# A change to a kernel

A Trainium2 kernel in raw Bass for eight cores. Each change is traced through the code before it is run; then its result is given, and at the end why.

## The inputs

From the reference program:

~~~python
kernel_name = 'mk_recurrent_d1_jaxref_r8_af2b8f'
~~~

The reference program's inputs, by name, type and shape, before any split over the cores:

~~~text
L0_attn_hidden_states: float32 [2, 512, 256]
L0_attn_Wq: float32 [256, 2048]
L0_attn_Wk: float32 [256, 2048]
L0_attn_Wv: float32 [256, 2048]
L0_attn_conv_q_w: float32 [2048, 4]
L0_attn_conv_k_w: float32 [2048, 4]
L0_attn_conv_v_w: float32 [2048, 4]
L0_attn_A_log: float32 [1, 1, 16, 1]
L0_attn_Wfa: float32 [256, 128]
L0_attn_Wfb: float32 [128, 2048]
L0_attn_dt_bias: float32 [2048]
L0_attn_Wb: float32 [256, 16]
L0_attn_Wga: float32 [256, 128]
L0_attn_Wgb: float32 [128, 2048]
L0_attn_o_norm_w: float32 [128]
L0_attn_Wo: float32 [2048, 256]
L0_ffn_gate_w: float32 [64, 256]
L0_ffn_gu_w: float32 [64, 128, 256]
L0_ffn_dp_w: float32 [64, 256, 64]
L0_ffn_sh_gate_w: float32 [64, 256]
L0_ffn_sh_up_w: float32 [64, 256]
L0_ffn_sh_down_w: float32 [256, 64]
L0_ffn_sh_gate1_w: float32 [1, 256]
~~~

## The kernel

This version passes the check below. Parts that the changes do not touch are left out, as marked.

~~~python
from contextlib import ExitStack
import numpy as np
import concourse.bass as bass
from concourse import mybir
F32 = mybir.dt.float32
U32 = mybir.dt.uint32
ACT = mybir.ActivationFunctionType
ALU = mybir.AluOpType
AX_X = mybir.AxisListType.X
CORES = 8
P = 128
BATCH, SEQ, HID = 2, 512, 256
HEADS, D = 16, 128
KT = HID // P
CH = 128
NC = SEQ // CH
HALF = CH // 2
LEV = 7
TILE = 32
TAIL = SEQ // (CORES // BATCH)
T0 = SEQ - TAIL
EXT = SEQ + TAIL
HEXT = EXT // 2
TAPS = 4
QW = TAIL + TAPS - 1
EXPERTS, INNER = 64, 64
PAIRS = EXPERTS // 2
PPU = PAIRS // HEADS
WPC = 8 * P + 3 * TAPS
NORM_EPS, LN_EPS = 1e-6, 1e-5
SMALL = 2.0 ** -7
NEG_BIG = -3.0e38
TOT_AT = [0] + [sum(EXT >> n for n in range(1, l)) for l in range(1, LEV + 1)]
NCONST = NC * P + P + 8 + 2 * HEADS + 1
assert TAIL == CH == P and PPU * HEADS == PAIRS
def build(nc, x_in, wproj, wout, wab, wrouter, wshared, wsh_down, wgu, wdown, consts_in, masks,
          beta_dram, route_dram, out):
    with ExitStack() as ctx:
        def sb(name, *shape, dt=F32):
            return ctx.enter_context(nc.sbuf_tensor(name, [shape[0], *shape[1:]], dt))
        def ps(name):
            return ctx.enter_context(nc.psum_tensor(name, [P, 512], F32))
        def sem(name):
            return ctx.enter_context(nc.semaphore(name))
        consts = sb("const_sb", P, NCONST)
        ident4 = consts[:, 0:NC * P]
        ident = consts[:, 0:P]
        ones = consts[:, NC * P:(NC + 1) * P]
        BI = (NC + 1) * P
# ... lines 50 to 68 left out
        def ring(name, n, cols, dt=F32):
            t = sb(name, P, n, cols, dt=dt)
            return lambda u: t[:, u % n, :]
        relz, ez, lz, hz = [ring(n, 2, SEQ) for n in ("relz", "ez", "lz", "hz")]
        small = ring("small", 2, SEQ)
        E = ring("E", 2, EXT)
# ... lines 75 to 79 left out
        tot = ring("tot", 3, EXT)
        Bt_all = sb("Bt", P, 2, LEV - 2, SEQ)
        Pt_all = sb("Pt", P, 3, TAIL)
        def Bt(u, l):
            return Bt_all[:, u % 2, l - 2, :]
        def Pt(u):
            return Pt_all[:, u % 3, :]
        Tt = ring("Tt", 3, SEQ)
        T = ring("T", 2, SEQ)
        W = ring("W", 2, SEQ)
# ... lines 90 to 93 left out
        R, U, S = [ring(n, 4, P) for n in ("R", "U", "S")]
        osq, ogw, orn, osc = [sb(n, P, TAIL) for n in ("osq", "ogw", "orn", "osc")]
        sg = ring("sg", 2, PPU * TAIL)
        FB = [ps("FB0"), ps("FB1"), ps("FB2")]
        LV = [ps("LV0"), ps("LV1")]
        IA, CHB, ACC = ps("IA"), ps("CHB"), ps("ACC")
        bank_w, bank_t = IA[:, 0:SEQ // 2], IA[:, SEQ // 2:SEQ]
        ch_r, ch_u, ch_s, ch_o = [CHB[:, n * P:(n + 1) * P] for n in range(4)]
        acc_f, acc_s = ACC[:, 0:HID], ACC[:, HID:2 * HID]
        steps = """project_g abs_z relu_z exp_z log_z square_z small_z poly_z select_z decay_z exp_g copy_e
# ... lines 104 to 107 left out
            inv_first diag_p turn_k copy_k
            out out_square out_gate out_norm out_log out_rsqrt out_scale out_project""".split()
        steps += [f"{n}{l}" for n in ("keys", "queries") for l in range(1, LEV + 1)]
        steps += [f"{n}{l}" for n in ("inv_w", "copy_w", "inv_t") for l in range(2, LEV)]
# ... lines 112 to 115 left out
        def series(name, parts):
            counted = sem(name)
            for n, part in enumerate(parts):
                done[f"{name}{part}"] = counted
                place[f"{name}{part}"] = (len(parts), n)
# ... lines 121 to 132 left out
        def after(eng, step, u):
            u = min(u, HEADS - 1)
            if u >= 0:
                per, n = place[step]
                eng.wait_ge(done[step], u * per + n + 1)
        d_x, d_const, d_mask, d_wab, d_pw = [sem(n) for n in ("d_x", "d_const", "d_mask", "d_wab", "d_pw")]
        d_beta, d_route, d_wbc, d_out = [sem(n) for n in ("d_beta", "d_route", "d_wbc", "d_out")]
        d_wp, d_bb, d_gu, d_dw, d_wo = [[sem(f"{n}{i}") for i in range(2)] for n in ("d_wp", "d_bb", "d_gu", "d_dw", "d_wo")]
        pro_v, pro_a, pro_p, pro_g = [sem(n) for n in ("pro_v", "pro_a", "pro_p", "pro_g")]
        end_v, end_a = sem("end_v"), sem("end_a")
        def loaded(eng, slots, u):
            eng.wait_ge(slots[u % 2], 16 * (u // 2 + 1))
        def run(step, u, *part):
            if 0 <= u < HEADS:
                step(u, *part)
        def halves(ap, s):
            return ap.rearrange("p (n two s) -> p n two s", two=2, s=s)
        def first(ap, s):
            return halves(ap, s)[:, :, 0, :]
        def second(ap, s):
            return halves(ap, s)[:, :, 1, :]
        def split(ap, s):
            return ap.rearrange("p (n s) -> p n s", s=s)
        def blocks(s):
            return [(2 * n * s, n * s) for n in range(HALF // s)]
        def chunk(ap, c):
            return ap[:, c * CH:(c + 1) * CH]
        def weight(u, n):
            return wpc[:, u % 2, n * P:(n + 1) * P]
        def tap_of(u, n, j):
            at = 8 * P + n * TAPS + j
            return wpc[:, u % 2, at:at + 1]
        def totals(u, l):
            if l == 0:
                return E(u)
            return tot(u)[:, TOT_AT[l]:TOT_AT[l] + (EXT >> l)]
# ... lines 169 to 179 left out
        sh_silu = xn[0:INNER, 1, 128:256]
        sh_hidden = pro[0:INNER, 0:TAIL]
        beta_sb = xn[0:HEADS, 2:4, :].rearrange("p a b -> p (a b)")
        stat = pro[:, 1192:1280]
        neg_mean, var, rstd = [stat[:, NC * n:NC * (n + 1)] for n in range(3)]
        top8, rsum, shg = stat[:, 16:24], stat[:, 24:25], stat[:, 25:26]
        sqx = Bt_all[:, 0, 0:2, :].rearrange("p a b -> p (a b)").rearrange("p (c h) -> p c h", c=NC)
        block = ctx.enter_context(nc.Block())
        @block.sync
        def _(sp):
            sp.dma_start(xw[:, :, :], x_in.rearrange("(t p) h -> p t h", p=P)).then_inc(d_x, 16)
            sp.dma_start(consts[:, :], consts_in).then_inc(d_const, 16)
            sp.dma_start(wab_sb, wab).then_inc(d_wab, 16)
            def load_projections(u):
                for step in ("project_g", "project_k", "project_v", "project_q", "conv_k3", "conv_v3", "conv_q3"):
                    after(sp, step, u - 2)
                sp.dma_start(wpc[:, u % 2, :], wproj[u * P:(u + 1) * P, :]).then_inc(d_wp[u % 2], 16)
            def load_beta(u):
                after(sp, "beta_k", u - 2)
                sp.dma_start(bb[:, u % 2, :], beta_dram[u:u + 1, :].to_broadcast([P, SEQ])).then_inc(d_bb[u % 2], 16)
            def load_gate_up(u):
                after(sp, "expert_up", u - 2)
                after(sp, "expert_gate", u - 2)
                sp.dma_start(gu[:, u % 2, :, :, :, :].rearrange("p a k g c -> p (a k g c)"),
                             wgu[u * P:(u + 1) * P, :]).then_inc(d_gu[u % 2], 16)
            def load_down(u):
                after(sp, "expert_down", u - 2)
                sp.dma_start(dw[:, u % 2, :, :].rearrange("p a h -> p (a h)"),
                             wdown[u * P:(u + 1) * P, :]).then_inc(d_dw[u % 2], 16)
            def load_out(u):
                after(sp, "out_project", u - 2)
                sp.dma_start(wo[:, u % 2, :], wout[u * P:(u + 1) * P, :]).then_inc(d_wo[u % 2], 16)
            load_projections(0)
            sp.dma_start(wsh_sb, wshared).then_inc(d_pw, 16)
            sp.dma_start(wr_sb, wrouter).then_inc(d_pw, 16)
            sp.dma_start(wsd_sb, wsh_down).then_inc(d_pw, 16)
            load_gate_up(0)
            sp.dma_start(mask[:, :, :], masks).then_inc(d_mask, 16)
            load_projections(1)
            load_down(0)
            sp.wait_ge(pro_a, PA_ROUTE)
            sp.dma_start(route_dram, route_t).then_inc(d_route, 16)
            sp.wait_ge(pro_a, PA_BETA)
            sp.dma_start(beta_dram, beta_sb).then_inc(d_beta, 16)
            sp.wait_ge(d_beta, 16)
            load_beta(0)
            sp.wait_ge(d_route, 16)
            for e in range(2):
                sp.dma_start(wbc[e * INNER:(e + 1) * INNER, :, :],
                             route_dram.rearrange("(n e) t -> e n t", e=2)[e:e + 1].to_broadcast([INNER, PAIRS, TAIL]))\
                    .then_inc(d_wbc, 16)
            load_beta(1)
            load_gate_up(1)
            load_down(1)
            load_out(0)
            load_out(1)
            for i in range(2, HEADS + 3):
                if 2 <= i < HEADS:
                    load_projections(i)
                if 2 <= i - 2 < HEADS:
                    load_down(i - 2)
                if 2 <= i - 1 < HEADS:
                    load_beta(i - 1)
                if 2 <= i < HEADS:
                    load_gate_up(i)
                if 2 <= i - 3 < HEADS:
                    load_out(i - 3)
            sp.wait_ge(end_v, END_OUT)
            sp.dma_start(out, xn[:, 3, :]).then_inc(d_out, 16)
            sp.wait_ge(d_out, 16)
        @block.tensor
        def _(pe):
            mm = pe.matmul
            def project_g(u):
                loaded(pe, d_wp, u)
                after(pe, "log_k", u - 1)
                mm(FB[0][:, :], weight(u, 6), fa[:, :], start=True, stop=True).then_inc(done["project_g"], 1)
            def project_k(u, k):
                if k == 0:
                    loaded(pe, d_wp, u)
                    after(pe, "log_q", u - 1)
                m = mm(FB[1][:, :], weight(u, 2 + k), xT[:, k, :], start=k == 0, stop=k == KT - 1)
                if k == KT - 1:
                    m.then_inc(done["project_k"], 1)
            def project_v(u, k):
                if k == 0:
                    loaded(pe, d_wp, u)
                    after(pe, "conv_q3", u - 1)
                m = mm(FB[2][:, :], weight(u, 4 + k), xT[:, k, :], start=k == 0, stop=k == KT - 1)
                if k == KT - 1:
                    m.then_inc(done["project_v"], 1)
            def project_q(u):
                loaded(pe, d_wp, u)
                after(pe, "copy_v", u - 1)
                after(pe, "conv_v3", u)
                for k in range(KT):
                    mm(FB[2][:, 0:QW], weight(u, k), xT[:, k, SEQ - QW:SEQ], start=k == 0, stop=k == KT - 1)
                mm(FB[2][:, 2 * P:2 * P + TAIL], weight(u, 7), ga[:, :], start=True, stop=True)\
                    .then_inc(done["project_q"], 1)
            def norm_k(u):
                after(pe, "square_k", u)
                after(pe, "expert_hidden", u)
                mm(FB[0][:, :], ones, sq_k(u), start=True, stop=True).then_inc(done["norm_k"], 1)
            def norm_q(u):
                after(pe, "square_q", u)
                after(pe, "conv_k3", u)
                mm(FB[1][:, 0:TAIL], ones, sq_q(u), start=True, stop=True).then_inc(done["norm_q"], 1)
            def level(u, l):
                s = 1 << l
                bank = LV[(0, 1, 0, 0, 0, 0, 1)[l]]
                if l == 0:
                    after(pe, "pair", u)
                elif l == 1:
                    after(pe, "fold", u)
                    after(pe, "fold_copy", u)
                else:
                    after(pe, f"keys{l}", u)
                    after(pe, f"queries{l}", u)
                if l == 0:
                    after(pe, "keep5", u - 1)
                elif l == 1:
                    after(pe, "keep6", u - 1)
                elif l == 2:
                    after(pe, "keep0", u)
                    after(pe, "inv_first", u)
                    after(pe, "diag_p", u)
                    after(pe, "fold_mul1", u)
                elif l == 3:
                    after(pe, "keep2", u)
                elif l == 4:
                    after(pe, "keep3", u)
                elif l == 5:
                    after(pe, "keep4", u)
                elif l == 6:
                    after(pe, "keep1", u)
                    after(pe, "inv1", u)
                if l == 0:
                    mm(bank[:, 0:HEXT + TAIL], ones, pairs(u), start=True, stop=True).then_inc(done["level0"], 1)
                    return
                if l == 1:
                    for c in range(NC):
                        mm(bank[:, c * HALF:(c + 1) * HALF], chunk(Kf(u), c), Qf(u)[:, c * HALF:(c + 1) * HALF],
                           start=True, stop=True)
                    mm(split(bank[:, SEQ // 2:HEXT], s), Ks(u)[:, T0:SEQ], second(KpQ(u)[:, SEQ:EXT], s),
                       start=True, stop=True).then_inc(done["level1"], 1)
                    return
                for c in range(NC):
                    n = 1 if c < NC - 1 else 2
                    to = split(bank[:, c * HALF:(c + n) * HALF], s)
                    q = second(KpQ(u)[:, c * CH:(c + n) * CH], s)
                    if s < TILE:
                        m = mm(to, chunk(Ks(u), c), q, start=True, stop=True)
                        continue
                    for b, (at, _) in enumerate(blocks(s)):
                        m = mm(to[at:at + s, b::HALF // s, :], chunk(Ks(u), c)[:, at:at + s], q[:, b::HALF // s, :],
                               start=True, stop=True)
                m.then_inc(done[f"level{l}"], 1)
            def turn_half(u):
                after(pe, f"inv{LEV - 2}", u)
                after(pe, "copy_k", u)
                half = slice(0, HALF)
                for c in range(NC):
                    m = pe.transpose(chunk(FB[0], c)[half, half], chunk(Tt(u), c)[half, half], ident[half, half])
                m.then_inc(done["turn_half"], 1)
            def inv_w(u, l):
                s = 1 << l
                after(pe, f"keep{l}", u)
                after(pe, f"turn_t{l - 1}" if l < LEV - 1 else "copy_half", u)
                if l == 2:
                    after(pe, "inv6", u - 1)
                elif l == 3:
                    after(pe, "inv2", u)
                elif l == 4:
                    after(pe, "inv3", u)
                elif l == 5:
                    after(pe, "inv4", u)
                elif l == 6:
                    after(pe, "inv5", u)
                for c in range(NC):
                    if s < TILE:
                        m = mm(split(bank_w[:, c * HALF:(c + 1) * HALF], s), chunk(Bt(u, l), c),
                               first(chunk(T(u), c), s), start=True, stop=True)
                        continue
                    for at, to in blocks(s):
                        fst, snd = slice(at, at + s), slice(at + s, at + 2 * s)
                        m = mm(bank_w[snd, c * HALF + to:c * HALF + to + s], chunk(Bt(u, l), c)[fst, snd],
                               chunk(T(u), c)[fst, fst], start=True, stop=True)
                m.then_inc(done[f"inv_w{l}"], 1)
            def inv_t(u, l):
                s = 1 << l
                after(pe, f"copy_w{l}", u)
                if l == 2:
                    after(pe, "copy_w2", u)
                elif l == 3:
                    after(pe, "copy_w3", u)
                elif l == 4:
                    after(pe, "copy_w4", u)
                elif l == 5:
                    after(pe, "copy_w5", u)
                elif l == 6:
                    after(pe, "copy_w6", u)
                for c in range(NC):
                    if s < TILE:
                        m = mm(split(bank_t[:, c * HALF:(c + 1) * HALF], s), chunk(W(u), c),
                               second(chunk(Tt(u), c), s), start=True, stop=True)
                        continue
                    for at, to in blocks(s):
                        fst, snd = slice(at, at + s), slice(at + s, at + 2 * s)
                        m = mm(bank_t[fst, c * HALF + to:c * HALF + to + s], chunk(W(u), c)[snd, fst],
                               chunk(Tt(u), c)[snd, snd], start=True, stop=True)
                m.then_inc(done[f"inv_t{l}"], 1)
            def turn_v(u):
                after(pe, "silu_v", u)
                after(pe, "conv_v3", u + 1)
                after(pe, "conv_q3", u)
                for c in range(NC):
                    m = pe.transpose(chunk(FB[2], c), chunk(act_v(u), c), ident)
                m.then_inc(done["turn_v"], 1)
            def turn_k(u):
                after(pe, f"keys{LEV}", u)
                after(pe, "abs_z", u + 2)
                after(pe, "relu_z", u + 2)
                after(pe, "log_k", u + 1)
                after(pe, "copy_half", u - 1)
                for c in range(NC - 1):
                    m = pe.transpose(chunk(FB[0], c), chunk(Ks(u), c), ident)
                m.then_inc(done["turn_k"], 1)
            def old(u, c):
                after(pe, f"state{c - 1}", u)
                after(pe, f"queries{LEV}", u)
                if c == 1:
                    after(pe, "state0", u)
                elif c == 2:
                    after(pe, "state1", u)
                elif c == 3:
                    after(pe, "state2", u)
                mm(ch_r, chunk(KpQ(u), c), S(2 * u + c % 2), start=True, stop=True).then_inc(done[f"old{c}"], 1)
            def solve(u, c):
                if c == 0:
                    after(pe, f"inv{LEV - 1}", u)
                    after(pe, "copy_v", u)
                else:
                    after(pe, f"right{c}", u)
                if c == 0:
                    after(pe, "out_log", u - 1)
                elif c == 1:
                    after(pe, "right1", u)
                elif c == 2:
                    after(pe, "right2", u)
                elif c == 3:
                    after(pe, "right3", u)
                mm(ch_u, chunk(Tt(u), c), R(2 * u + c % 2) if c else chunk(vT(u), 0), start=True, stop=True)\
                    .then_inc(done[f"solve{c}"], 1)
            def grow(u, c):
                after(pe, f"copy_u{c}", u)
                after(pe, "copy_k", u)
                if c == 0:
                    after(pe, "copy_u0", u)
                elif c == 1:
                    after(pe, "copy_u1", u)
                elif c == 2:
                    after(pe, "copy_u2", u)
                mm(ch_s, chunk(ksT(u), c), U(2 * u + c % 2), start=True, stop=True).then_inc(done[f"grow{c}"], 1)
            def read_out(u):
                c = NC - 1
                after(pe, f"copy_u{c}", u)
                after(pe, "diag_p", u)
                after(pe, f"keep{LEV - 1}", u)
                after(pe, "copy_u3", u)
                mm(ch_o, S(2 * u + c % 2), KpQ(u)[:, SEQ:EXT], start=True, stop=False)
                mm(ch_o, U(2 * u + c % 2), Pt(u), start=False, stop=True).then_inc(done["out"], 1)
            def out_norm(u):
                after(pe, "out_square", u)
                after(pe, "out_gate", u)
                mm(ch_r, ones, osq[:, :], start=True, stop=True).then_inc(done["out_norm"], 1)
            def out_project(u):
                after(pe, "out_scale", u)
                loaded(pe, d_wo, u)
                mm(acc_s, osc[:, :], wo[:, u % 2, :], start=False, stop=u == HEADS - 1).then_inc(done["out_project"], 1)
            def expert_gate_up(u, g):
                if g == 0:
                    loaded(pe, d_gu, u)
                    after(pe, "copy_half", u - 2)
                    after(pe, "abs_z", u)
                    after(pe, "relu_z", u)
                for a in range(PPU):
                    for k in range(KT):
                        m = mm(FB[0][:, (g * PPU + a) * TAIL:(g * PPU + a + 1) * TAIL], gu[:, u % 2, a, k, g, :],
                               xT[:, k, T0:SEQ], start=k == 0, stop=k == KT - 1)
                m.then_inc(done[("expert_gate", "expert_up")[g]], 1)
            def expert_down(u):
                loaded(pe, d_dw, u)
                after(pe, "expert_weigh", u)
                for a in range(PPU):
                    m = mm(acc_f, sg(u)[:, a * TAIL:(a + 1) * TAIL], dw[:, u % 2, a, :], start=False,
                           stop=False)
                m.then_inc(done["expert_down"], 1)
            pe.wait_ge(d_const, 16)
            for h in range(2):
                pe.wait_ge(pro_v, PV_XN + 2 * h)
                for k in range(KT):
                    for t in range(2):
                        m = pe.transpose(LV[h][:, (2 * k + t) * P:(2 * k + t + 1) * P],
                                         xn[:, 2 * h + t, k * P:(k + 1) * P], ident)
                m.then_inc(pro_p, 1)
            pe.wait_ge(d_wab, 16)
            pe.wait_ge(pro_a, PA_XT)
            pe.wait_ge(pro_v, PV_XT)
            for k in range(KT):
                m = mm(FB[0][:, :], wab_sb[:, k, 0:P], xT[:, k, :], start=k == 0, stop=k == KT - 1)
            m.then_inc(pro_p, 1)
            for k in range(KT):
                m = mm(FB[1][:, 0:TAIL], wab_sb[:, k, P:2 * P], xT[:, k, T0:SEQ], start=k == 0, stop=k == KT - 1)
            m.then_inc(pro_p, 1)
            pe.wait_ge(d_pw, 48)
            for k in range(KT):
                m = mm(CHB[:, 0:EXPERTS + 1], xT[:, k, T0:SEQ], wr_sb[:, k, :], start=k == 0, stop=k == KT - 1)
            m.then_inc(pro_p, 1)
            for g in range(2):
                for k in range(KT):
                    m = mm(LV[0][0:INNER, g * TAIL:(g + 1) * TAIL], wsh_sb[:, k, g * INNER:(g + 1) * INNER],
                           xT[:, k, T0:SEQ], start=k == 0, stop=k == KT - 1)
            m.then_inc(pro_p, 1)
            def finish_prologue():
                for k in range(KT):
                    m = mm(IA[0:HEADS, :], wsh_sb[:, k, P:P + HEADS], xT[:, k, :], start=k == 0, stop=k == KT - 1)
                m.then_inc(pro_p, 1)
                pe.wait_ge(pro_g, 1)
                mm(ACC[:, :], W(0)[:, 0:P], ident4, start=True, stop=False)
                pe.wait_ge(pro_v, PV_SH)
                pe.transpose(CHB[0:EXPERTS, P:P + TAIL], routed, ident)
                mm(CHB[:, 2 * P:2 * P + HID], sh_hidden, wsd_sb, start=True, stop=True).then_inc(pro_p, 1)
            pe.wait_ge(pro_a, PA_GA)
            for i in range(HEADS + 4):
                if i == 1:
                    finish_prologue()
                if i == 2:
                    pe.wait_ge(pro_a, PA_ROUTE)
                    pe.wait_ge(pro_v, PV_END)
                run(expert_gate_up, i - 1, 0)
                run(inv_w, i - 3, 6)
                run(level, i - 2, 2)
                run(inv_t, i - 3, 6)
                run(expert_gate_up, i - 1, 1)
                run(out_project, i - 4)
                run(inv_w, i - 2, 2)
                run(solve, i - 3, 0)
                run(level, i - 2, 3)
                run(grow, i - 3, 0)
                run(inv_t, i - 2, 2)
                run(project_v, i, 0)
                run(expert_down, i - 2)
                run(old, i - 3, 1)
                run(level, i - 2, 4)
                run(solve, i - 3, 1)
                run(inv_w, i - 2, 3)
                run(project_v, i, 1)
                run(grow, i - 3, 1)
                run(inv_t, i - 2, 3)
                run(norm_q, i - 1)
                run(old, i - 3, 2)
                run(norm_k, i - 1)
                run(level, i - 2, 5)
                run(solve, i - 3, 2)
                run(inv_w, i - 2, 4)
                run(project_g, i)
                run(grow, i - 3, 2)
                run(inv_t, i - 2, 4)
                run(level, i - 2, 6)
                run(project_k, i, 0)
                run(old, i - 3, 3)
                run(project_k, i, 1)
                run(inv_w, i - 2, 5)
                run(solve, i - 3, 3)
                run(level, i - 1, 0)
                run(turn_k, i - 2)
                run(inv_t, i - 2, 5)
                run(read_out, i - 3)
                run(turn_v, i - 1)
                run(level, i - 1, 1)
                run(turn_half, i - 2)
                run(project_q, i)
                run(out_norm, i - 3)
        @block.vector
        def _(ve):
            stt, ts, tt = ve.scalar_tensor_tensor, ve.tensor_scalar, ve.tensor_tensor
            def poly_z(u):
                after(ve, "square_z", u)
                stt(hz(u), hz(u), 13.0 / 16, ez(u), ALU.add, ALU.mult).then_inc(done["poly_z"], 1)
            def copy_e(u):
                after(ve, "exp_g", u)
                after(ve, "queries1", u - 2)
                ve.tensor_copy(E(u)[:, SEQ:EXT], E(u)[:, T0:SEQ]).then_inc(done["copy_e"], 1)
            def select_z(u):
                after(ve, "poly_z", u)
                after(ve, "small_z", u)
                after(ve, "log_z", u)
                ve.copy_predicated(lz(u), small(u).bitcast(U32), hz(u)).then_inc(done["select_z"], 1)
            def decay_z(u):
                after(ve, "select_z", u)
                after(ve, "relu_z", u)
                stt(lz(u), lz(u), neg_exp_a[:, u:u + 1], relz(u), ALU.mult, ALU.subtract)\
                    .then_inc(done["decay_z"], 1)
            def conv_k(u, j):
                if j == 1:
                    after(ve, "tap_k", u)
                else:
                    after(ve, f"conv_k{j - 1}", u)
                stt(act_k(u)[:, j:SEQ], FB[1][:, 0:SEQ - j], tap_of(u, 1, TAPS - 1 - j), act_k(u)[:, j:SEQ],
                    ALU.mult, ALU.add).then_inc(done[f"conv_k{j}"], 1)
            def conv_v(u, j):
                if j == 1:
                    after(ve, "tap_v", u)
                else:
                    after(ve, f"conv_v{j - 1}", u)
                stt(act_v(u)[:, j:SEQ], FB[2][:, 0:SEQ - j], tap_of(u, 2, TAPS - 1 - j), act_v(u)[:, j:SEQ],
                    ALU.mult, ALU.add).then_inc(done[f"conv_v{j}"], 1)
            def conv_q(u, j):
                if j == 1:
                    after(ve, "tap_q", u)
                    after(ve, "gate_copy", u)
                else:
                    after(ve, f"conv_q{j - 1}", u)
                stt(act_q(u), FB[2][:, TAPS - 1 - j:QW - j], tap_of(u, 0, TAPS - 1 - j), act_q(u),
                    ALU.mult, ALU.add).then_inc(done[f"conv_q{j}"], 1)
            def unit_k(u):
                after(ve, "rsqrt_k", u)
                after(ve, "silu_k", u)
                after(ve, "beta_k", u - 2)
                tt(kn(u), act_k(u), rn_k(u), ALU.mult).then_inc(done["unit_k"], 1)
            def unit_q(u):
                after(ve, "rsqrt_q", u)
                after(ve, "silu_q", u)
                after(ve, "level0", u - 2)
                tt(qn(u), act_q(u), rn_q(u), ALU.mult).then_inc(done["unit_q"], 1)
            def decay_k(u):
                after(ve, "unit_k", u)
                after(ve, "exp_g", u)
                after(ve, f"old{NC - 1}", u - 3)
                after(ve, f"level{LEV - 1}", u - 3)
                stt(KpQ(u)[:, 0:SEQ], kn(u), -1.0, E(u)[:, 0:SEQ], ALU.mult, ALU.mult).then_inc(done["decay_k"], 1)
            def decay_q(u):
                after(ve, "unit_q", u)
                after(ve, "exp_g", u)
                after(ve, "out", u - 3)
                tt(KpQ(u)[:, SEQ:EXT], qn(u), E(u)[:, T0:SEQ], ALU.mult).then_inc(done["decay_q"], 1)
            def queries(u, l):
                s = 1 << (l - 1)
                after(ve, f"level{l - 1}" if l > 1 else "pair", u)
                if l == 1:
                    after(ve, "copy_e", u)
                else:
                    after(ve, f"total{l - 1}", u)
                lo = CH if l == LEV else 0
                q = second(KpQ(u)[:, lo:EXT], s)
                by = halves(totals(u, l - 1)[:, lo // s:], 1)[:, :, 0, :]
                tt(q, q, by.to_broadcast([P, (EXT - lo) // (2 * s), s]), ALU.mult).then_inc(done[f"queries{l}"], 1)
            def keep(u, l):
                s = 1 << l
                bank = LV[(0, 1, 0, 0, 0, 0, 1)[l]]
                after(ve, f"level{l}", u)
                if l > 1:
                    after(ve, f"inv_w{l}", u - 2)
                    ve.copy_predicated(second(Bt(u, l), s), split(mask[:, l, 0:SEQ // 2].bitcast(U32), s),
                                       split(bank[:, 0:SEQ // 2], s))
                    after(ve, f"keep{l - 1}", u)
                elif l == 1:
                    after(ve, "diag_p", u)
                else:
                    after(ve, "out", u - 3)
                ve.copy_predicated(second(Pt(u), s), split(mask[:, l, SEQ // 2:HEXT].bitcast(U32), s),
                                   split(bank[:, SEQ // 2:HEXT], s)).then_inc(done[f"keep{l}"], 1)
            def diag_p(u):
                after(ve, "keep0", u)
                ve.copy_predicated(Pt(u), ident.bitcast(U32), LV[(0, 1, 0, 0, 0, 0, 1)[0]][:, HEXT:HEXT + TAIL])\
                    .then_inc(done["diag_p"], 1)
            def inverse(u, l):
                s = 1 << l
                if l == 0:
                    after(ve, "level0", u)
                    after(ve, f"solve{NC - 1}", u - 3)
                    src = LV[(0, 1, 0, 0, 0, 0, 1)[0]][:, 0:SEQ // 2]
                elif l == 1:
                    after(ve, "level1", u)
                    src = LV[(0, 1, 0, 0, 0, 0, 1)[1]][:, 0:SEQ // 2]
                else:
                    after(ve, f"inv_t{l}", u)
                    src = bank_t
                ve.copy_predicated(second(Tt(u), s), split(mask[:, l, 0:SEQ // 2].bitcast(U32), s), split(src, s))\
                    .then_inc(done[f"inv{l}" if l else "inv_first"], 1)
            def fold(u):
                after(ve, "level0", u)
                after(ve, "keys1", u)
                after(ve, "queries1", u)
                after(ve, "level1", u - 2)
                below = split(LV[(0, 1, 0, 0, 0, 0, 1)[0]][:, 0:SEQ // 2], 2)
                k, q = split(Ks(u), 4), split(KpQ(u)[:, 0:SEQ], 4)
                kf, qf = split(Kf(u), 4), split(Qf(u), 2)
                tt(kf[:, :, 0], k[:, :, 1], below[:, :, 0], ALU.mult).then_inc(done["fold_mul0"], 1)
                tt(qf[:, :, 1], q[:, :, 2], below[:, :, 1], ALU.mult).then_inc(done["fold_mul1"], 1)
                after(ve, "fold_mul1", u)
                tt(kf[:, :, 0], kf[:, :, 0], k[:, :, 0], ALU.add)
                tt(qf[:, :, 1], qf[:, :, 1], q[:, :, 3], ALU.add).then_inc(done["fold"], 1)
            def turn_t(u, l):
                after(ve, f"inv{l}", u)
                if l == 1:
                    after(ve, "inv_first", u)
                    after(ve, f"inv_w{LEV - 1}", u - 2)
                else:
                    after(ve, f"inv_w{l}", u)
                if 2 << l < TILE:
                    t = ve.transpose(T(u), Tt(u))
                else:
                    t = ve.transpose(first(T(u), TILE), first(Tt(u), TILE))
                t.then_inc(done[f"turn_t{l}"], 1)
            def right(u, c):
                after(ve, f"old{c}", u)
                after(ve, "copy_v", u)
                after(ve, f"solve{c}", u - 2)
                tt(R(2 * u + c % 2), chunk(vT(u), c), ch_r, ALU.add).then_inc(done[f"right{c}"], 1)
            def state(u, c):
                after(ve, f"grow{c}", u)
                after(ve, "out", u - 2)
                if c == 0:
                    ve.tensor_copy(S(2 * u + 1), ch_s).then_inc(done["state0"], 1)
                    return
                after(ve, f"state{c - 1}", u)
                after(ve, f"total{LEV}", u)
                stt(S(2 * u + (c + 1) % 2), S(2 * u + c % 2), totals(u, LEV)[:, c:c + 1], ch_s, ALU.mult, ALU.add)\
                    .then_inc(done[f"state{c}"], 1)
            def expert_hidden(u):
                after(ve, "expert_silu", u)
                after(ve, "expert_up", u)
                tt(sg(u), sg(u), FB[0][:, PPU * TAIL:2 * PPU * TAIL], ALU.mult).then_inc(done["expert_hidden"], 1)
            def out_gate(u):
                after(ve, "out_square", u)
                after(ve, "gate_sigmoid", u)
                after(ve, "out_scale", u - 1)
                stt(ogw[:, :], ch_o, onorm, gate(u), ALU.mult, ALU.mult).then_inc(done["out_gate"], 1)
            def out_scale(u):
                after(ve, "out_rsqrt", u)
                after(ve, "out_gate", u)
                after(ve, "out_project", u - 1)
                tt(osc[:, :], ogw[:, :], orn[:, :], ALU.mult).then_inc(done["out_scale"], 1)
            def chained(ins, n):
                ins.then_inc(pro_v, 1)
                ve.wait_ge(pro_v, n)
# ... lines 727 to 729 left out
            for h in range(2):
                c = slice(2 * h, 2 * h + 2)
                ve.wait_ge(pro_a, PA_SQ + 2 * h)
                ve.tensor_reduce(var[:, c], sqx[:, c, :], AX_X, ALU.add).then_inc(pro_v, 1)
            ve.wait_ge(pro_a, PA_RSTD)
            for c in range(NC):
                ts(xn[:, c, :], xw[:, c, :], neg_mean[:, c:c + 1], rstd[:, c:c + 1], ALU.add, ALU.mult).then_inc(pro_v, 1)
            ve.wait_ge(pro_p, 1)
            ve.tensor_copy(xT[:, :, 0:2 * P], LV[0][:, :].rearrange("p (k t) -> p k t", k=KT)).then_inc(pro_v, 1)
            ve.wait_ge(pro_a, PA_EXPA)
            ts(neg_exp_a[:, :], exp_a[:, :], -1.0, None, ALU.mult)
            tt(exp_a_dt[:, :], exp_a[:, :], dt_bias, ALU.mult).then_inc(pro_v, 1)
# ... lines 742 to 746 left out
            chained(tt(logits, logits, top8[:, 0:1].to_broadcast([P, EXPERTS]), ALU.subtract), PV_CENTRED)
            ve.wait_ge(pro_a, PA_EXPR)
            chained(tt(routed, lmask, logits, ALU.mult), PV_CENTRED + 1)
            chained(ve.tensor_reduce(rsum, routed, AX_X, ALU.add), PV_CENTRED + 2)
            chained(ve.reciprocal(rsum, rsum), PV_CENTRED + 3)
            chained(ts(routed, routed, rsum, None, ALU.mult), PV_ROUTE)
            for i in range(HEADS + 4):
                if i == 1:
                    ve.wait_ge(pro_a, PA_SH)
                    tt(sh_hidden, sh_silu, LV[0][0:INNER, TAIL:2 * TAIL], ALU.mult).then_inc(pro_v, 1)
                    ve.wait_ge(pro_g, PG_END)
                    ve.wait_ge(d_mask, 16)
                if i == 2:
                    ve.wait_ge(pro_p, 8)
                    ve.wait_ge(pro_a, PA_SHG)
                    ts(f_shared[:, :], CHB[:, 2 * P:2 * P + HID], shg, None, ALU.mult).then_inc(pro_v, 1)
                run(keep, i - 2, 1)
# ... lines 764 to 825 left out
        def _(ac):
            A = ac.activation
            LOGEXP = "natural_log_exp_and_others"
            def abs_z(u):
                after(ac, "project_g", u)
                after(ac, "select_z", u - 2)
                A(ez(u), FB[0][:, :], ACT.Abs, bias=dt_bias[:, u:u + 1]).then_inc(done["abs_z"], 1)
            def relu_z(u):
                after(ac, "project_g", u)
                after(ac, "decay_z", u - 2)
                A(relz(u), FB[0][:, :], ACT.Relu, bias=exp_a_dt[:, u:u + 1], scale=exp_a[:, u:u + 1])\
                    .then_inc(done["relu_z"], 1)
            def exp_z(u):
                after(ac, "abs_z", u)
                A(ez(u), ez(u), ACT.Exp, scale=-1.0).then_inc(done["exp_z"], 1)
            def log_z(u):
                after(ac, "exp_z", u)
                after(ac, "exp_g", u - 2)
                A(lz(u), ez(u), ACT.Ln, bias=one).then_inc(done["log_z"], 1)
            def square_z(u):
                after(ac, "exp_z", u)
                after(ac, "select_z", u - 2)
                A(hz(u), ez(u), ACT.Square, bias=poly_bias, scale=3.0 ** -0.5).then_inc(done["square_z"], 1)
            def small_z(u):
                after(ac, "exp_z", u)
                after(ac, "select_z", u - 2)
                A(small(u), ez(u), ACT.Relu, scale=-1.0, bias=small_bound).then_inc(done["small_z"], 1)
            def exp_g(u):
                after(ac, "decay_z", u)
                after(ac, "queries1", u - 2)
                after(ac, "keys1", u - 2)
                after(ac, "total1", u - 2)
                A(E(u)[:, 0:SEQ], lz(u), ACT.Exp).then_inc(done["exp_g"], 1)
            def tap_k(u):
                after(ac, "project_k", u)
                after(ac, "unit_k", u - 2)
                A(act_k(u), FB[1][:, :], ACT.Copy, scale=tap_of(u, 1, TAPS - 1)).then_inc(done["tap_k"], 1)
            def tap_v(u):
                after(ac, "project_v", u)
                after(ac, "turn_v", u - 2)
                A(act_v(u), FB[2][:, :], ACT.Copy, scale=tap_of(u, 2, TAPS - 1)).then_inc(done["tap_v"], 1)
            def tap_q(u):
                after(ac, "project_q", u)
                after(ac, "unit_q", u - 2)
                A(act_q(u), FB[2][:, TAPS - 1:QW], ACT.Copy, scale=tap_of(u, 0, TAPS - 1)).then_inc(done["tap_q"], 1)
            def gate_copy(u):
                after(ac, "project_q", u)
                after(ac, "out_gate", u - 3)
                A(gate(u), FB[2][:, 2 * P:2 * P + TAIL], ACT.Copy).then_inc(done["gate_copy"], 1)
            def silus(u):
                if u == 0:
                    ac.wait_ge(pro_p, 6)
                    A(sh_silu, LV[0][0:INNER, 0:TAIL], ACT.Silu).then_inc(pro_a, 1)
                after(ac, "expert_gate", u)
                after(ac, "expert_up", u)
# ... lines 881 to 889 left out
                if u == 0:
                    ac.wait_ge(pro_p, 8)
                    A(route_t, CHB[0:EXPERTS, P:P + TAIL], ACT.Copy).then_inc(pro_a, 1)
                    A(beta_sb, IA[0:HEADS, :], ACT.Sigmoid).then_inc(pro_a, 1)
                    A(shg, shared_gate, ACT.Sigmoid).then_inc(pro_a, 1)
                A(gate(u), gate(u), ACT.Sigmoid).then_inc(done["gate_sigmoid"], 1)
                ac.preload_act_table_set(LOGEXP)
            def log_k(u):
                after(ac, "norm_k", u)
                after(ac, "unit_k", u - 2)
                A(rn_k(u), FB[0][:, :], ACT.Ln, bias=eps).then_inc(done["log_k"], 1)
            def rsqrt_k(u):
                after(ac, "log_k", u)
                A(rn_k(u), rn_k(u), ACT.Exp, scale=-0.5).then_inc(done["rsqrt_k"], 1)
            def log_q(u):
                after(ac, "norm_q", u)
                after(ac, "unit_q", u - 2)
                A(rn_q(u), FB[1][:, 0:TAIL], ACT.Ln, bias=eps).then_inc(done["log_q"], 1)
            def rsqrt_q(u):
                after(ac, "log_q", u)
                A(rn_q(u), rn_q(u), ACT.Exp, scale=-0.5, bias=lscale).then_inc(done["rsqrt_q"], 1)
            def copy_half(u):
                after(ac, "turn_half", u)
                after(ac, f"inv_w{LEV - 2}", u)
                A(first(T(u)[0:HALF], HALF), first(FB[0][0:HALF, :], HALF), ACT.Copy).then_inc(done["copy_half"], 1)
            def copy_w(u, l):
                s = 1 << l
                after(ac, f"inv_w{l}", u)
                if l == 2:
                    after(ac, f"inv_t{LEV - 1}", u - 2)
                else:
                    after(ac, f"inv_t{l - 1}", u)
                A(first(W(u), s), split(bank_w, s), ACT.Copy).then_inc(done[f"copy_w{l}"], 1)
            def copy_v(u):
                after(ac, "turn_v", u)
                after(ac, f"right{NC - 1}", u - 3)
                after(ac, "solve0", u - 3)
                A(vT(u), FB[2][:, :], ACT.Copy).then_inc(done["copy_v"], 1)
            def copy_k(u):
                after(ac, "turn_k", u)
                after(ac, f"grow{NC - 2}", u - 2)
                A(ksT(u), FB[0][:, 0:SEQ - TAIL], ACT.Copy).then_inc(done["copy_k"], 1)
            def copy_u(u, c):
                after(ac, f"solve{c}", u)
                after(ac, "out", u - 2)
                A(U(2 * u + c % 2), ch_u, ACT.Copy).then_inc(done[f"copy_u{c}"], 1)
            def out_square(u):
                after(ac, "out", u)
                after(ac, "out_norm", u - 1)
                A(osq[:, :], ch_o, ACT.Square).then_inc(done["out_square"], 1)
            def out_log(u):
                after(ac, "out_norm", u)
                after(ac, "out_scale", u - 1)
                A(orn[:, :], ch_r, ACT.Ln, scale=1.0 / D, bias=eps).then_inc(done["out_log"], 1)
            def out_rsqrt(u):
                after(ac, "out_log", u)
                A(orn[:, :], orn[:, :], ACT.Exp, scale=-0.5).then_inc(done["out_rsqrt"], 1)
            ac.preload_act_table_set(LOGEXP)
            ac.wait_ge(d_const, 16)
            A(exp_a[:, :], a_log, ACT.Exp).then_inc(pro_a, 1)
            ac.wait_ge(pro_v, PV_MEAN)
            for c in range(NC):
                A(sqx[:, c, :], xw[:, c, :], ACT.Square, bias=neg_mean[:, c:c + 1]).then_inc(pro_a, 1)
            ac.wait_ge(pro_v, PV_VAR)
            A(var, var, ACT.Ln, bias=ln_eps, scale=1.0 / HID).then_inc(pro_a, 1)
            ac.wait_ge(pro_a, PA_RSTD - 1)
            A(rstd, var, ACT.Exp, scale=-0.5).then_inc(pro_a, 1)
            ac.wait_ge(pro_p, 2)
            A(xT[:, :, 2 * P:4 * P], LV[1][:, :].rearrange("p (k t) -> p k t", k=KT), ACT.Copy).then_inc(pro_a, 1)
            ac.wait_ge(pro_p, 3)
            A(fa[:, :], FB[0][:, :], ACT.Copy).then_inc(pro_a, 1)
            ac.wait_ge(pro_p, 4)
            A(ga[:, :], FB[1][:, 0:TAIL], ACT.Copy).then_inc(pro_a, 1)
            ac.wait_ge(pro_v, PV_CENTRED)
            A(logits, logits, ACT.Exp).then_inc(pro_a, 1)
            for i in range(HEADS + 4):
                run(copy_w, i - 3, 6)
# ... lines 967 to 999 left out
        def _(gp):
            tt = gp.tensor_tensor
            def square_k(u):
                after(gp, "silu_k", u)
                after(gp, "norm_k", u - 2)
                tt(sq_k(u), act_k(u), act_k(u), ALU.mult).then_inc(done["square_k"], 1)
            def square_q(u):
                after(gp, "silu_q", u)
                after(gp, "norm_q", u - 2)
                tt(sq_q(u), act_q(u), act_q(u), ALU.mult).then_inc(done["square_q"], 1)
            def beta_k(u):
                loaded(gp, d_bb, u)
                after(gp, "unit_k", u)
                after(gp, "turn_k", u - 2)
                after(gp, f"level{LEV - 1}", u - 2)
                tt(Ks(u), kn(u), bb[:, u % 2, :], ALU.mult).then_inc(done["beta_k"], 1)
            def total(u, l):
                src = totals(u, l - 1)
                if l == 1:
                    after(gp, "copy_e", u)
                    after(gp, f"state{NC - 2}", u - 3)
                else:
                    after(gp, f"total{l - 1}", u)
                by = src.rearrange("p (n two) -> p n two", two=2)
                tt(totals(u, l), by[:, :, 0], by[:, :, 1], ALU.mult).then_inc(done[f"total{l}"], 1)
            def keys(u, l):
                s = 1 << (l - 1)
                after(gp, f"level{l - 1}" if l > 1 else "pair", u)
                if l == 1:
                    after(gp, "exp_g", u)
                else:
                    after(gp, f"total{l - 1}", u)
                hi = SEQ - CH if l == LEV else SEQ
                k = first(Ks(u)[:, 0:hi], s)
                by = halves(totals(u, l - 1)[:, 0:hi // s], 1)[:, :, 1, :]
                tt(k, k, by.to_broadcast([P, hi // (2 * s), s]), ALU.mult).then_inc(done[f"keys{l}"], 1)
            def pair(u):
                after(gp, "beta_k", u)
                after(gp, "decay_k", u)
                after(gp, "decay_q", u)
                after(gp, "unit_q", u)
                after(gp, "level0", u - 2)
                q, k = second(KpQ(u), 1), first(Ks(u), 1)
                tail = Ks(u)[:, T0:SEQ]
                tt(split(pairs(u)[:, 0:SEQ // 2], 1), q[:, 0:SEQ // 2, :], k, ALU.mult)
                tt(split(pairs(u)[:, SEQ // 2:HEXT], 1), q[:, SEQ // 2:HEXT, :], first(tail, 1), ALU.mult)
                tt(pairs(u)[:, HEXT:HEXT + TAIL], qn(u), tail, ALU.mult).then_inc(done["pair"], 1)
            def fold_copy(u):
                after(gp, "keys1", u)
                after(gp, "queries1", u)
                after(gp, "level1", u - 2)
                gp.tensor_copy(split(Kf(u), 4)[:, :, 1], split(Ks(u), 4)[:, :, 1])
                gp.tensor_copy(split(Qf(u), 2)[:, :, 0], split(KpQ(u)[:, 0:SEQ], 4)[:, :, 2]).then_inc(done["fold_copy"], 1)
            def expert_weigh(u):
                if u == 0:
                    gp.wait_ge(d_wbc, 32)
                after(gp, "expert_hidden", u)
                tt(sg(u), sg(u), wbc[:, PPU * u:PPU * (u + 1), :].rearrange("p a t -> p (a t)"), ALU.mult)\
                    .then_inc(done["expert_weigh"], 1)
# ... lines 1059 to 1064 left out
            for n in range(3):
                gp.tensor_copy(Tt(n), ident4).then_inc(pro_g, 1)
            gp.wait_ge(pro_v, PV_VAR)
            for n in range(2):
# ... lines 1069 to 1090 left out
PA_EXPA, PA_SQ, PA_RSTD, PA_XT, PA_FA, PA_GA, PA_EXPR, PA_SH, PA_ROUTE, PA_BETA, PA_SHG = 1, 3, 7, 8, 9, 10, 11, 12, 13, 14, 15
PV_MEAN, PV_VAR, PV_XN, PV_XT, PV_LOGITS, PV_CENTRED, PV_ROUTE, PV_SH, PV_END = 2, 4, 6, 9, 11, 15, 19, 20, 21
PG_END = 8
END_OUT = 3
def kernel(**inputs):
# ... lines 1096 to 1098 left out
    def k_tiles(w):
        return w.reshape(KT, P, -1).transpose(1, 0, 2)
    def per_head(w):
        return w.reshape(KT, P, HEADS, D).transpose(2, 1, 0, 3)
    def head_cols(w, n):
        return w.reshape(HEADS, D, n)
# ... lines 1105 to 1111 left out
    consts[:, 0:NC * P] = np.tile(np.eye(P, dtype=np.float32), (1, NC))
    consts[:, NC * P:(NC + 1) * P] = 1.0
    at = (NC + 1) * P
    consts[:, at:at + 6] = [NORM_EPS, -0.5 * np.log(D), LN_EPS, 1.0, -0.25 * 3.0 ** 0.5, SMALL]
    consts[:, at + 8:at + 8 + HEADS] = g["dt_bias"].reshape(HEADS, D).T
    consts[:, at + 8 + HEADS:at + 8 + 2 * HEADS] = np.broadcast_to(g["A_log"].reshape(1, HEADS), (P, HEADS))
    consts[:, at + 8 + 2 * HEADS] = g["o_norm_w"]
    masks = np.zeros((P, LEV, NC + 1, HALF), np.float32)
    for l in range(LEV):
        s = 1 << l
        i = np.arange(CH).reshape(-1, 2, s)[:, 1].reshape(-1)
        j = np.arange(CH)[:, None]
        masks[:, l] = ((j // (2 * s) == i // (2 * s)) & (j % (2 * s) < s)).astype(np.float32)[:, None, :]
    shared = {
# ... lines 1126 to 1145 left out
    aps = [nc.dram_tensor(k, v.shape, F32, kind="ExternalInput").ap() for k, v in in_maps[0].items()]
    beta = nc.dram_tensor("beta_rows", [HEADS, SEQ], F32, kind="Internal").ap()
    route = nc.dram_tensor("route_rows", [EXPERTS, TAIL], F32, kind="Internal").ap()
    out = nc.dram_tensor("out", [TAIL, HID], F32, kind="ExternalOutput").ap()
# ... lines 1150 to 1154 left out
~~~

## The check

Each version is built for the chip and then run in the instruction-level simulator with its race detector on. The run must end, and the outputs must be finite and agree with the reference within bounds. A version can fail by a data race, a semaphore race, a deadlock, NaN or inf, wrong values, a read of memory that it has not written, or a refusal by the build. The simulator fills memory that was never written with NaN and refuses most reads of bytes that still belong to an earlier tile. The race detector takes semaphore waits and drains, with what follows from them, as order. Queue order serves between TensorE's matmuls and transposes, except in the row-tile case below; on another engine it does not order a compute instruction's write after an earlier compute instruction's read, whatever the distance. It also counts as data races, when nothing orders them, two engines on one PSUM bank and 32-partition quadrant, reads included; two matmuls from different row tiles of one tiling mode into one bank and quadrant; and two Pool instructions in which different Q7 cores both read or both write the same 16 partitions, the cores being counted from each operand's start partition. A wait on an engine's compute instruction covers its earlier compute instructions. Most reads of SBUF or PSUM bytes last written under another tensor's name are refused, padding included.

## Change 1, to the kernel above

~~~diff
--- before.py
+++ after.py
@@ -357,8 +357,11 @@
                     after(pe, "inv5", u)
                 for c in range(NC):
                     if s < TILE:
-                        m = mm(split(bank_w[:, c * HALF:(c + 1) * HALF], s), chunk(Bt(u, l), c),
-                               first(chunk(T(u), c), s), start=True, stop=True)
+                        for b in range(CH // TILE):
+                            own = slice(b * TILE, (b + 1) * TILE)
+                            at = c * HALF + b * TILE // 2
+                            m = mm(split(bank_w[own, at:at + TILE // 2], s), chunk(Bt(u, l), c)[own, own],
+                                   first(chunk(T(u), c)[own, own], s), start=True, stop=True)
                         continue
                     for at, to in blocks(s):
                         fst, snd = slice(at, at + s), slice(at + s, at + 2 * s)
@@ -380,8 +383,11 @@
                     after(pe, "copy_w6", u)
                 for c in range(NC):
                     if s < TILE:
-                        m = mm(split(bank_t[:, c * HALF:(c + 1) * HALF], s), chunk(W(u), c),
-                               second(chunk(Tt(u), c), s), start=True, stop=True)
+                        for b in range(CH // TILE):
+                            own = slice(b * TILE, (b + 1) * TILE)
+                            at = c * HALF + b * TILE // 2
+                            m = mm(split(bank_t[own, at:at + TILE // 2], s), chunk(W(u), c)[own, own],
+                                   second(chunk(Tt(u), c)[own, own], s), start=True, stop=True)
                         continue
                     for at, to in blocks(s):
                         fst, snd = slice(at, at + s), slice(at + s, at + 2 * s)
@@ -514,8 +520,9 @@
                 if i == 1:
                     finish_prologue()
                 if i == 2:
-                    pe.wait_ge(pro_a, PA_ROUTE)
+                    pe.wait_ge(pro_a, PA_BETA)
                     pe.wait_ge(pro_v, PV_END)
+                    mm(IA[:, :], W(0)[:, 0:P], ident4, start=True, stop=True)
                 run(expert_gate_up, i - 1, 0)
                 run(inv_w, i - 3, 6)
                 run(level, i - 2, 2)
~~~

### Trace

1. The diff, hunk by hunk.
 - `inv_w`, branch `s < TILE` (l = 2, 3, 4). One 128-row matmul per chunk becomes four 32x32 ones, with `own` = 32b..32b+32 on Bt, T and the output, and output columns c*64 + 16b .. +16 of `bank_w` (IA columns 0..255).
 - `inv_t`, same branch. The same cut applies to W, Tt and `bank_t` (IA columns 256..511).
 - PE loop, i == 2. The `pro_a` wait goes from PA_ROUTE (13) to PA_BETA (14), and a new matmul of `W(0)[:, 0:P]` with `ident4` writes all 512 columns of IA.

2. Shapes. For l = 2, s = 4: `split(bank_w[own, at:at+16], 4)` is [32, 4, 4], and `first(chunk(T)[own, own], 4)` splits 32 columns into 4 groups of 8 and keeps 4, so [32, 4, 4]. For l = 3 both sides are [32, 2, 8], and for l = 4 [32, 1, 16]. The stationary operand is [32, 32]. The last piece, c = 3, b = 3, has at = 192 + 48 = 240 and ends at 256, the edge of `bank_w`. Start partitions are 0/32/64/96 on both sides, which are the legal tile positions. Both operands of each matmul start at the same partition.

3. Is the column map the one that `copy_w` expects? `first(W(u), s)` takes bank column n*s for column group n of width 2s. Block b covers groups 32b/(2s) onwards, hence bank columns from 16b. For s = 8, b = 2: the groups are 4 and 5, and the bank columns 32..47, equal to 16*2 .. +16. The map agrees.

4. Does the cut drop any needed term? Bt(u, l) takes values only where the mask has j // (2s) == i // (2s), with 2s at most 32, so a needed output row in block b sums over k in block b. The required W entries lie in the same 2s block, since T's needed part is the inverse so far. `inverse` keeps only masked positions, again in one 2s block. The needed sum for `bank_t[j, i]` is therefore over k in `own`. Off-block terms could only come from old level 5 and 6 entries left in the three-deep Tt ring, and the cut removes those. No wanted term is lost.

5. What do the unwritten parts of IA hold? `copy_w` reads `split(bank_w, s)` over all 128 partitions and 256 columns, while `inv_w` for l = 2 now writes 16 of each 64 columns per quadrant. Likewise `inverse` reads all of `bank_t`. The beta projection had written IA only on partitions 0..15. Without more, this would be a read of unwritten PSUM. The new line `mm(IA[:, :], W(0)[:, 0:P], ident4, start=True, stop=True)` writes 128 x 512 elements before `run(inv_w, 0, 2)` in the same trip i = 2. Every later read meets written, finite bytes.

6. Could the off-block values reach a result? They enter W through `copy_w`. For l = 2..4 `inv_t` reads only `chunk(W(u), c)[own, own]`. For l = 5 it reads `W[snd, fst]`, for instance rows 32..63, columns 0..31, which `copy_w` fills from `bank_w[32:64, 0:32]`, written by `inv_w` for l = 5 just before. For l = 6 it is rows 64..127, columns 0..63, also fresh. In `bank_t` the mask of `copy_predicated` discards the rest. The old values never get through.

7. Is W(0) zero at i = 2? `finish_prologue` at i = 1 uses `W(0)[:, 0:P]` after `pro_g` 1 to start ACC at zero; the initialising lines themselves are left out. The first printed writer after that is `copy_w(0, 2)`, which waits for `inv_w2` of head 0. That matmul is later on PE than the new one, so the wait also covers the new read. Even a nonzero finite value would be harmless by step 6.

8. Does the new write meet the sigmoid reading IA? Counting `pro_a`: exp 1, squares 5, var 6, rstd 7, xT 8, fa 9, ga 10, router exp 11, sh_silu 12, route 13, beta 14. The wait for 14 puts `A(beta_sb, IA[0:HEADS, :], ...)` before the write. The old value 13 would have left it open; the raised constant closes it. Shared gate is 15 and does not read IA.

9. Can the stronger wait lock up? The beta activation follows route directly on ACT, both behind `pro_p` 8, which PE raises at the end of `finish_prologue` in trip 1. Nothing between 13 and 14 needs PE's trip 2, so PE proceeds.

10. Order of the IA initialisation against row tiles. The first `inv_w2(0)` runs as row tiles 0..3, and queue order is not claimed here. It waits for `keep2`, and `keep` waits for `level2`, a PE instruction issued after the initialisation. A wait on that instruction covers the earlier one, so this is ordered by semaphores.

11. Row tiles into one bank and quadrant. New pieces map row tile b to quadrant b only, for both `inv_w` and `inv_t`, so the four concurrent ones share IA but not a quadrant. The mixed places include:
 - `inv_w5` sends row tile 0 to quadrant 1, where `inv_t4` used row tile 1. It waits for `turn_t4`, behind `inv4`, behind `inv_t4`.
 - `inv_t5` sends row tile 1 to quadrant 0, where `inv_t4` used tile 0. It comes after `copy_w5`, hence after `inv_w5`, so it is ordered too.
 - `inv_w2(u+1)` uses tile 0 in quadrant 0 after `inv_t5(u)` and `inv_t6(u)`; `after(pe, "inv6", u - 1)` orders it.

12. Bits and completion. Each small matmul has `start=True`, which clears bits in its bank x quadrant but not data, as the Trainium skill's PSUM page states; no group of `inv_w` or `inv_t` in IA adds across instructions, since each is complete at once. ACC, where accumulation is open, is another bank. The single increment sits on the last matmul (c = 3, b = 3), and the TensorE page has matmuls finishing in program order, so `copy_w` and `inverse` see all sixteen pieces.

13. Other engines on IA. `copy_w` reads after `inv_w`, `inv_t` waits for `copy_w`, `inverse` waits for `inv_t`, and the next `inv_w` waits for the previous `inv`. For head 0 the first cross-engine reader after the initialisation is `copy_w2`. Those waits still stand and now bracket the smaller pieces as well.

14. Weighing. The riskiest access is the full read of IA by `copy_w2(0)` over columns that the cut no longer writes; the new IA matmul closes it, and `PA_BETA` keeps that matmul off the sigmoid. Left-out lines (W and Bt initialisation) leave a small remainder. The forecast is that the version passes.

Verdict before the run: it passes the check (chance of passing: 90 in 100).

### Result

The version passed the check. It also gave the right result on a Trainium2 chip.

## Why change 1 passed

A near version read memory that it had not written, or went out of bounds:

~~~text
RuntimeError: Attempt to read data for psum tensor IA (id: 6) accessed memory that's partially uninitialized
~~~

From that version to this one:

~~~diff
--- before.py
+++ after.py
@@ -521,6 +521,7 @@
                     finish_prologue()
                 if i == 2:
-                    pe.wait_ge(pro_a, PA_ROUTE)
+                    pe.wait_ge(pro_a, PA_BETA)
                     pe.wait_ge(pro_v, PV_END)
+                    mm(IA[:, :], W(0)[:, 0:P], ident4, start=True, stop=True)
                 run(expert_gate_up, i - 1, 0)
                 run(inv_w, i - 3, 6)
~~~

The easiest break is the read of IA. For `s < TILE` each 32-partition quadrant now writes only 16 of every 64 columns. `copy_w` still reads `split(bank_w, s)` and `inverse` still reads `src = bank_t`, all 128 partitions by 256 columns. The old full-height matmuls had covered those bytes. Earlier, only `IA[0:HEADS, :]` was written, which is partitions 0 to 15.

`mm(IA[:, :], W(0)[:, 0:P], ident4, start=True, stop=True)` now writes the whole bank before head 0's `inv_w2`. The near version lacks exactly this line and the raised wait. Its message, a partially uninitialized IA, fits that. The reading instruction is not named; it is likely head 0's `copy_w` at l = 2. The rule that unwritten bytes may as a rule not be read comes from the check and the message.

`pe.wait_ge(pro_a, PA_BETA)` orders the new write after the sigmoid that reads `IA[0:HEADS, :]`, but by the printed lines that order already stood. PE also waits for `PV_END` (21), the count that `f_shared` adds, and the Vector engine issues `f_shared` only after `ve.wait_ge(pro_a, PA_SHG)` (15), which comes after beta (14). The new matmul with the old wait is not run.

The stale values never count: `inv_t` takes `[own, own]`, levels 5 and 6 read W blocks just refilled, and the mask discards the rest. In the new pieces row tile b writes only quadrant b, so these concurrent tiles never share a bank and quadrant.

The trace in hindsight. The forecast was right. Step 5 decided it: the cut leaves parts of IA unwritten and the new full-bank matmul fills them. The near run confirms that hazard. Steps 6 and 11 close the stale values and the row tiles; the recounts hold: route 13, beta 14, `pro_p` 8, sixteen pieces per level. Step 8 is right that the write comes after the sigmoid, but false in saying that the old value 13 would have left it open: the unchanged wait for `PV_END`, through `PA_SHG`, already orders it. Step 14 repeats this where it credits `PA_BETA` with keeping the matmul off the sigmoid. Step 7 leaned on left-out initialisation of W, and step 4 on that of Bt; the pass settles both for the simulator, and the right result on the chip agrees.

To carry over. When a matmul that filled a PSUM region is cut into diagonal blocks while its readers still take the whole region, check who first writes the remaining bytes, and that this write waits for earlier readers of the bank on other engines.
